# A change to a kernel

A Trainium2 kernel in raw Bass. Each change is traced through the code before it is run; then its result is given, and at the end why.

## The inputs

From the reference program:

~~~python
kernel_name = 'mk_xattn_ffn_d1_seqx_r8_8a40aa'
~~~

The reference program's inputs, by name, type and shape:

~~~text
x: float32 [4, 256, 128]
ctx_768: float32 [4, 256, 96]
L0_xattn_q_w: float32 [128, 128]
L0_xattn_q_b: float32 [128]
L0_xattn_kv_w: float32 [96, 256]
L0_xattn_kv_b: float32 [256]
L0_xattn_proj_w: float32 [128, 128]
L0_xattn_proj_b: float32 [128]
L0_ffn_ln1_w: float32 [128]
L0_ffn_ln2_w: float32 [128]
L0_ffn_Wq: float32 [128, 128]
L0_ffn_bq: float32 [128]
L0_ffn_Wk: float32 [128, 32]
L0_ffn_bk: float32 [32]
L0_ffn_Wv: float32 [128, 32]
L0_ffn_bv: float32 [32]
L0_ffn_qn_w: float32 [8]
L0_ffn_kn_w: float32 [8]
L0_ffn_Wg: float32 [8, 8]
L0_ffn_bg: float32 [8]
L0_ffn_Wo: float32 [128, 128]
L0_ffn_bo: float32 [128]
L0_ffn_Wr: float32 [128, 8]
L0_ffn_br: float32 [8]
L0_ffn_W1: float32 [8, 128, 512]
L0_ffn_b1: float32 [8, 512]
L0_ffn_W2: float32 [8, 256, 128]
L0_ffn_b2: float32 [8, 128]
~~~

## The kernel

This version passes the check below. Parts that the changes do not touch are left out, as marked.

~~~python
import numpy as np
import concourse.bass as bass
from concourse import mybir
from contextlib import ExitStack
B, T, C = 4, 256, 128
CD = 96
H, HD = 16, 8
G = 4
E, HID = 8, 256
P = 128
TT = T // P
NT = B * TT
QKV = C + 2 * G * HD
NPART = 3
ROWS = NPART * NPART * HD
KROWS = 96
RING = 3
PRING = 4
UNITS, BEATS = 4, 8
SCALE = HD ** -0.5
NEWTON = 3
GROUPS = 2
# ... lines 23 to 25 left out
BIAS = 2 * HID + C
# ... lines 27 to 29 left out
N_I, N_IP, N_BEF = 0, P, 2 * P
NNUM = N_BEF + E * E
R_VB, R_PB, R_BQKV, R_BO, R_BR = 0, C, 2 * C, 2 * C + QKV, 3 * C + QKV
NROW = R_BR + E
def tuned(nc, x, ctxT, cols, rows, wq, wk, wv, wp, wqkv, wg, wo, wr, w1, w2, bias, ident, tri, rope,
# ... lines 35 to 39 left out
    with ctx:
        def sb(name, shape, dt=fp32):
            return ctx.enter_context(nc.sbuf_tensor(name, shape, dt))
# ... lines 43 to 46 left out
        X = sb("X", [P, NT, C])
        CT = sb("CT", [CD, B * T])
        COL = sb("COL", [P, NCOL])
        ROW = sb("ROW", [P, NROW])
        WQ, WK, WV = sb("WQ", [C, C]), sb("WK", [CD, C]), sb("WV", [CD, C])
        WP, WQKV = sb("WP", [C, C]), sb("WQKV", [C, QKV])
        WG, WO, WR = sb("WG", [C, C]), sb("WO", [C, C]), sb("WR", [C, E])
        W1 = sb("W1", [C, E, 2 * HID])
        W2 = sb("W2", [P, E, 2, C])
        BF = sb("BF", [E, BIAS])
        BPT = sb("BPT", [E, NPART, BIAS], bf16)
        BROW = sb("BROW", [KROWS, E * BIAS], bf16)
        ID = sb("ID", [P, P])
        IDB = sb("IDB", [P, P], bf16)
        TRI = sb("TRI", [P, P])
        TRIB = sb("TRIB", [P, 4, P], bf16)
        ROPE = sb("ROPE", [P, TT, 2, HD])
        REV = sb("REV", [P, E])
# ... lines 65 to 68 left out
        NUM = sb("NUM", [P, NNUM])
        BEFB = sb("BEFB", [P, P], bf16)
        ONEB = sb("ONEB", [P, P], bf16)
        XB = sb("XB", [P, NT, C])
        X1 = sb("X1", [P, NT, C])
        Z = sb("Z", [P, TT, C])
        ZB = sb("ZB", [P, NT, C])
        HR = sb("HR", [P, NT, 2, C])
# ... lines 77 to 79 left out
        XN = sb("XN", [P, TT, C])
        XNT = sb("XNT", [C, T])
        QKF = sb("QKF", [P, 2, T])
        R1 = sb("R1", [P, 2, T])
        PT = sb("PT", [P, NPART, 2, T], bf16)
        QA = [sb(f"QA{i}", [KROWS, H, T], bf16) for i in range(RING)]
        KA = [sb(f"KA{i}", [KROWS, H, T], bf16) for i in range(RING)]
        VA = [sb(f"VA{i}", [P, TT, H, 32]) for i in range(RING)]
        VB = [sb(f"VB{i}", [P, TT, G, 32]) for i in range(RING)]
        NEGM = sb("NEGM", [P, TT, H])
        MHL = sb("MHL", [P, 2, H, TT], bf16)
        MTS = sb("MTS", [2 * TT * H, P], bf16)
        EX = [sb(f"EX{i}", [P, 4 * T]) for i in range(PRING)]
        OS = sb("OS", [P, 2 * T])
        RC = sb("RC", [P, 16, 2])
        ON = sb("ON", [P, 16, 16])
        ONT = sb("ONT", [C, T])
        ST2 = sb("ST2", [P, TT, 6])
        MV2 = sb("MV2", [P, TT, 2])
        SM2 = sb("SM2", [P, 8, TT])
        HZ = sb("HZ", [P, TT, C])
        HT = sb("HT", [C, T])
        QKVS = sb("QKVS", [P, TT, QKV])
        NH2 = H + G
        SQ = sb("SQ", [P, TT, NH2 * HD])
        SSQ = sb("SSQ", [P, TT * NH2])
        RQ = sb("RQ", [P, TT * NH2])
# ... lines 107 to 118 left out
        OH = sb("OH", [P, NT, E], bf16)
# ... lines 120 to 150 left out
        ld = {k: sem(f"ld_{k}") for k in ("x0", "x1", "ctx", "cols", "rows", "id", "wqk", "wv", "wp", "wqkv",
                                          "tri", "rope", "wg", "wo", "wr", "w1", "w2", "bias", "rev", "num", "pad")}
        cst = sem("constants_ready")
        route_cst = sem("route_cst")
        bias_rows = sem("bias_rows")
        xb_ready = sem("xb_ready")
# ... lines 157 to 163 left out
        pv = sem("pv")
        mx_scores = sem("mx_scores")
        mx_taken = sem("mx_taken")
        mhl = sem("mhl")
        m_t = sem("m_t")
        mts = sem("mts")
        m_rows = [sem(f"m_rows{i}") for i in range(RING)]
# ... lines 171 to 174 left out
        xn_t = sem("xn_t")
# ... lines 176 to 183 left out
        stacked = [sem(f"stacked{i}") for i in range(RING)]
# ... lines 185 to 189 left out
        pj = sem("pj")
        x1 = sem("x1")
        mv2 = sem("mv2")
        rstd2 = sem("rstd2")
        hz = sem("hz")
        hz_t = sem("hz_t")
# ... lines 196 to 201 left out
        qn_t = sem("qn_t")
# ... lines 203 to 216 left out
        h_stored = [sem(f"h_stored{b}") for b in range(B)]
# ... lines 218 to 229 left out
        at_sb = sem("at_sb")
        y_ps = sem("y_ps")
        done = sem("done")
# ... lines 233 to 257 stand in the diff
                return k if i == A_V and has(k, B) else None
            for b in range(B):
                if BEATS * k + i == max(BEATS * b - BEATS // 2, 0) + step:
# ... lines 261 to 270 stand in the diff
                    return g
            return None
        def expert_steps(k, i):
            now = BEATS * k + i
            if now < LAST:
                return [(g, now - START[g]) for g in range(GROUPS) if -1 <= now - START[g] < ET + 3]
            return [(g, s) for g in range(GROUPS) for s in range(-1, ET + 3) if START[g] + s >= LAST]
# ... lines 278 to 284 left out
        def nbanks(e):
            return 16 if e < B else 12
        def bank_of(e, k):
            if e < B:
# ... lines 289 to 299 left out
        def _(sp):
            sp.dma_start(X[:, 0:TT, :], x[:, 0:TT, :]).then_inc(ld["x0"], 16)
            sp.dma_start(CT[:, :], ctxT).then_inc(ld["ctx"], 16)
            sp.dma_start(COL[:, :], cols).then_inc(ld["cols"], 16)
            sp.dma_start(WK[:, :], wk).then_inc(ld["wqk"], 16)
            sp.dma_start(WV[:, :], wv).then_inc(ld["wv"], 16)
            sp.dma_start(X[:, TT:NT, :], x[:, TT:NT, :]).then_inc(ld["x1"], 16)
            for i in range(RING):
                sp.dma_start(KA[i][ROWS:KROWS, :, :].rearrange("p h t -> p (h t)").bitcast(fp32),
                             ones_row.broadcast_to([KROWS - ROWS, H * T // 2])).then_inc(ld["pad"], 16)
                sp.dma_start(QA[i][ROWS:KROWS, :, :].rearrange("p h t -> p (h t)").bitcast(fp32),
                             zero_row.broadcast_to([KROWS - ROWS, H * T // 2])).then_inc(ld["pad"], 16)
            def stack(e):
                nk = H if e < B else G
                k_e = k_rows[e] if e < B else k2_rows[e - B]
                sp.wait_ge(part3, e + 1)
                for c in range(NPART):
                    sp.dma_start(q_rows[e, :, c].rearrange("i p t -> p i t"), PT[:, :, 0, :]).then_inc(q_out, 16)
                for c in range(NPART):
                    sp.dma_start(k_e[c].rearrange("j p t -> p j t"), PT[0:nk * HD, :, 1, :]).then_inc(k_out, 16)
                if e >= RING:
                    sp.wait_ge(scores, BEATS * (e - RING + 1))
                sp.wait_ge(q_out, 16 * NPART * (e + 1))
                sp.dma_start(QA[e % RING][0:ROWS, :, :].rearrange("p h t -> p (h t)"),
                             q_rows[e].rearrange("i j (d h) t -> (i j d) (h t)", h=H)).then_inc(stacked[e % RING], 16)
# ... lines 325 to 333 stand in the diff
                at_row = T * (b % (B // GROUPS))
                sp.dma_start(h_rows[b // (B // GROUPS)][at_row:at_row + T].rearrange("(t p) c -> p t c", p=P),
                             HR[:, TT * b:TT * b + TT, :, :].rearrange("p t a c -> p t (a c)"))\
                    .then_inc(h_stored[b], 16)
            sp.wait_ge(scattered, 16 * NET)
        @block.gpsimd
        def _(pool):
            n = [0]
            def link(ins):
                n[0] += 1
                ins.then_inc(pool_step, 1)
                pool.wait_ge(pool_step, n[0])
            def rsqrt(out_, in_, w, mult, eps):
                link(pool.tensor_scalar(out_, in_, mult, eps, ALU.mult, ALU.add))
# ... lines 348 to 350 left out
            pool.tensor_scalar(QBS[:, :], COL[:, C_QB:C_QB + 1], SCALE, None, ALU.mult).then_inc(cst, 1)
            pool.tensor_scalar(QNS[:, :], COL[:, C_QN:C_QN + 1], SCALE, None, ALU.mult).then_inc(cst, 1)
            pool.tensor_scalar(BGH[:, :], COL[:, C_BG:C_BG + 1], 0.5, None, ALU.mult).then_inc(cst, 1)
            def ln1_rstd(b):
                pool.wait_ge(mv1, b + 1)
                if b:
                    pool.wait_ge(xn, b)
                rsqrt_last = rsqrt(SM1[:, 0, :], MV1[:, :, 1], TT, 1.0, 1e-5)
                rsqrt_last.then_inc(rstd1, 1)
            def split_rest(e):
                pool.wait_ge(part1, e + 1)
                pool.tensor_tensor(R1[:, :, :], QKF[:, :, :], PT[:, 0, :, :], ALU.subtract).then_inc(rest1, 1)
                pool.wait_ge(rest1, e + 1)
# ... lines 364 to 399 stand in the diff
                    pool.wait_ge(hz, b)
                pool.tensor_tensor(SM2[:, 2:4, :], SM2[:, 0:2, :],
# ... lines 402 to 405 left out
                for t in range(TT):
                    link(pool.tensor_scalar(Z[:, t, :], X1[:, TT * b + t, :],
                                            MV2[:, t, 0:1], SM2[:, 2, t:t + 1], ALU.subtract, ALU.mult))
                pool.tensor_tensor(ZB[:, TT * b:TT * b + TT, :], Z[:, :, :],
                                   ROW[:, None, R_BO:R_BO + C].broadcast_to([P, TT, C]), ALU.add)\
                    .then_inc(z_ready, 1)
            def head_squares(b):
                pool.wait_ge(qkvs, b + 1)
                if b:
                    pool.wait_ge(ssq, b)
                pool.tensor_tensor(SQ[:, :, :], QKVS[:, :, 0:NH2 * HD], QKVS[:, :, 0:NH2 * HD], ALU.mult)\
                    .then_inc(sq, 1)
                if b >= RING:
                    pool.wait_ge(pv, BEATS * (B + b - RING + 1))
                for s in range(2):
                    pool.tensor_copy(
                        VB[b % RING][:, :, :, 8 * s:8 * s + 8].rearrange("p k (r s) c -> p k r s c", s=2)[:, :, :, s, :],
                        QKVS[:, :, NH2 * HD:QKV].rearrange("p k (r s c) -> p k r s c", s=2, c=HD)[:, :, :, s, :])\
                        .then_inc(vb, 1)
            def rms3(b):
                pool.wait_ge(ss3, b + 1)
                if b:
                    pool.wait_ge(h2, b)
                rsqrt(SS3[:, 1, :], SS3[:, 0, :], TT, 1.0 / C, 1e-6).then_inc(rstd3, 1)
            def causal(e, i):
                u, kt = i // 2, i % 2
                w = T if kt == 0 else P
                g = BEATS * e + i
# ... lines 434 to 437 left out
            gathered_in_slots = [[] for _ in range(GROUPS)]
# ... lines 439 to 442 left out
            def gather(g, j):
                if j == 0:
                    pool.wait_ge(idx, g + 1)
                    if g:
                        pool.wait_ge(pv, BEATS * NE)
                    for b in range(B * g // GROUPS, B * (g + 1) // GROUPS):
# ... lines 449 to 452 left out
            def scatter(g, j):
                pool.wait_ge(done, ET * g + j + 1)
                pool.indirect_dma_start(out, bass.IndirectOffsetOnAxis(IDX[g][:, 1, j:j + 1], 0),
                                        rows_of(ET * g + j, C, 2 * C), None, bounds_check=B * T - 1, oob_is_err=False)\
                    .then_inc(scattered, 16)
# ... lines 458 to 464 stand in the diff
                        causal(*now)
                    b = at("qkv", k, i)
# ... lines 467 to 469 left out
                    if b:
                        split_rest(b)
                    b = at("qn_t", k, i)
                    if b is not None:
                        split_rest(b + 4)
                    b = at("pj", k, i)
                    if b is not None:
                        ln2_rstd(b)
                    b = at("wo", k, i)
                    if b is not None:
                        pool.wait_ge(xp, b + 1)
# ... lines 481 to 488 stand in the diff
                            gather(g, j)
                    for g, s in expert_steps(k, i):
                        if has_tile(s - 3):
                            scatter(g, s - 3)
            for j in range(ET):
                if j not in gathered_in_slots[GROUPS - 1]:
                    gather(GROUPS - 1, j)
            for g, s in expert_steps(SLOTS, 0):
# ... lines 497 to 499 left out
        def _(act):
            n = [0]
            def link(ins):
                n[0] += 1
                ins.then_inc(act_step, 1)
                act.wait_ge(act_step, n[0])
# ... lines 506 to 523 stand in the diff
                    act.wait_ge(k_out, 16 * NPART * e)
                act.wait_ge(qkf, e + 1)
                act.activation(PT[:, 0, :, :], QKF[:, :, :], ACT.Copy).then_inc(part1, 1)
                act.wait_ge(rest1, e + 1)
                act.activation(PT[:, 1, :, :], R1[:, :, :], ACT.Copy).then_inc(part2, 1)
            def expert_step(g, s):
# ... lines 530 to 536 left out
                if has_tile(s):
# ... lines 538 to 541 left out
                    act.activation(TJ[n % 2][:, :], U[n % 2][:, HID:2 * HID], ACT.Tanh, scale=0.5).then_inc(tj, 1)
# ... lines 543 to 546 left out
            for k in range(SLOTS):
                for i in range(BEATS):
                    if attention_at(k, i):
                        e, beat = attention_at(k, i)
                        g = BEATS * e + beat
                        w = 4 * T if e < B or beat % 2 == 0 else 4 * P
                        act.wait_ge(scores, g + 1)
                        if g >= PRING:
                            act.wait_ge(pv, g - PRING + 1)
                        act.activation(EX[g % PRING][:, 0:w], S[g % 2][:, 0:w], ACT.Exp).then_inc(probs, 1)
                    b = at("o_sb", k, i)
                    if b is not None:
                        act.wait_ge(pv, BEATS * (b + 1))
# ... lines 560 to 567 stand in the diff
                        act.activation(MTS[:, :], MSB[0:2 * TT * H, 0:P], ACT.Copy).then_inc(mts, 1)
                        act.wait_ge(mts, e + 1)
                        for part in range(2):
                            r = ROWS + part
                            act.dma_start(QA[e % RING][r:r + 1, :, :].rearrange("p h (q t) -> p (h q) t", q=TT),
                                          MTS[part * TT * H:(part + 1) * TT * H, :]).then_inc(m_rows[e % RING], 16)
                    b = project_at(k, i, A_STATS)
                    if b is not None:
                        act.wait_ge(xn_t, b + 1)
# ... lines 577 to 580 left out
                    if b is not None:
                        act.wait_ge(qk_ps, b + 1)
                        act.wait_ge(cst, 1)
# ... lines 584 to 586 left out
                        act.activation(QKF[:, 1, :], MS[:, T:2 * T], ACT.Identity,
                                       bias=COL[:, C_KB:C_KB + 1]).then_inc(qkf, 1)
                        split(b)
                    b = at("hz_t", k, i)
                    if b is not None:
                        act.wait_ge(hz_t, b + 1)
# ... lines 593 to 596 left out
                    if b is not None:
                        act.wait_ge(qn_t, b + 1)
                        qkf_free(b + 4)
                        act.activation(QKF[:, 0, :], MS[:, 0:T], ACT.Copy, scale=QNS[:, :])
                        act.activation(QKF[0:G * HD, 1, :], MS[0:G * HD, T:2 * T], ACT.Copy,
                                       scale=COL[0:G * HD, C_KN:C_KN + 1]).then_inc(qkf, 1)
                        split(b + 4)
                    b = at("wo", k, i)
# ... lines 605 to 616 left out
                            act.wait_ge(lg_ps, b)
                        act.activation(H2T[:, :], MS[:, 0:T], ACT.Copy,
                                       scale=COL[:, C_LN2:C_LN2 + 1]).then_inc(h2t, 1)
# ... lines 620 to 628 stand in the diff
                    b = at("gate", k, i)
                    if b is not None:
                        act.wait_ge(gate_ps, b + 1)
# ... lines 632 to 634 left out
                        act.activation(TH[:, :], MS[:, 0:T], ACT.Tanh, bias=BGH[:, :], scale=0.5).then_inc(th, 1)
                    for g, s in expert_steps(k, i):
                        expert_step(g, s)
            for g, s in expert_steps(SLOTS, 0):
                expert_step(g, s)
        @block.vector
        def _(dve):
            n = [0]
            def link(ins):
                n[0] += 1
                ins.then_inc(dve_step, 1)
                dve.wait_ge(dve_step, n[0])
# ... lines 647 to 653 left out
            def maxima(e, k):
                heads, q, w = bank_of(e, k)
                g = banks_before(e) + k
                if k == 0 and e:
                    dve.wait_ge(mhl, e)
                dve.wait_ge(mx_scores, g + 1)
                dve.tensor_reduce(out=NEGM[:, q, heads[0]:heads[-1] + 1],
                                  in_=MX[g % 2][:, 0:len(heads) * w].rearrange("p (h t) -> p h t", t=w),
                                  axis=AX.X, op=ALU.max, negate=True).then_inc(mx_taken, 1)
            def minus_maxima(e):
                dve.wait_ge(mx_taken, banks_before(e + 1))
                if e:
                    dve.wait_ge(m_t, e)
                link(dve.tensor_copy(MHL[:, 0, :, :], NEGM[:, :, :].rearrange("p q h -> p h q")))
                dve.tensor_tensor(MHL[:, 1, :, :], NEGM[:, :, :].rearrange("p q h -> p h q"), MHL[:, 0, :, :],
                                  ALU.subtract).then_inc(mhl, 1)
            def values(b):
                dve.wait_ge(v_ps, b + 1)
                dve.wait_ge(va_zero, 4 * (b % RING) + 2)
                dve.wait_ge(ld["rows"], 16)
                if b >= RING:
                    dve.wait_ge(pv, BEATS * (b - RING + 1))
# ... lines 676 to 686 left out
            def route(g):
                oh_ = OH[:, GT_ * g:GT_ * g + GT_, :]
                number = NUM[:, N_I:N_I + P]
                if g == 0:
                    dve.wait_ge(ld["num"], 16)
# ... lines 692 to 724 left out
            def indices(g):
# ... lines 726 to 731 left out
                dve.tensor_scalar(IDX[g][:, 1, :], IDF[:, 1, :], float(SKIP), None, ALU.add).then_inc(idx, 1)
            def expert_step(g, s):
                if has_tile(s):
# ... lines 735 to 738 left out
                    dve.scalar_tensor_tensor(AJ[n % 2][:, :], TJ[n % 2][:, :], 1.0, U[n % 2][:, 0:HID],
                                             ALU.add, ALU.mult).then_inc(aj, 1)
# ... lines 741 to 746 left out
                if has_tile(s - 2):
                    n = ET * g + s - 2
                    dve.wait_ge(y_ps, n + 1)
                    dve.scalar_tensor_tensor(rows_of(n, C, 2 * C), Y, 0.5, rows_of(n, C, 2 * C),
                                             ALU.mult, ALU.add).then_inc(done, 1)
            for k in range(SLOTS):
                for i in range(BEATS):
                    b = project_at(k, i, A_STATS)
                    if b is not None:
                        dve.wait_ge(ld["x1" if b else "x0"], 16)
# ... lines 757 to 766 stand in the diff
                        if b:
                            dve.wait_ge(xn_t, b)
                        for t in range(TT):
                            last = dve.tensor_scalar(XN[:, t, :], X[:, TT * b + t, :], MV1[:, t, 0:1],
                                                     SM1[:, 0, t:t + 1], ALU.subtract, ALU.mult)
# ... lines 772 to 774 left out
                    b = at("qkv", k, i)
                    if b is not None:
# ... lines 777 to 780 left out
                        dve.tensor_tensor(QKVS[:, :, :], MS[:, 0:TT * QKV].rearrange("p (t c) -> p t c", t=TT),
                                          ROW[:, None, R_BQKV:R_BQKV + QKV].broadcast_to([P, TT, QKV]), ALU.add)                            .then_inc(qkvs, 1)
                        dve.wait_ge(qkvs, b + 1)
                        dve.wait_ge(ld["rope"], 16)
# ... lines 785 to 794 left out
                    if b is not None:
                        dve.wait_ge(sq, b + 1)
                        dve.tensor_reduce(out=SSQ[:, :], in_=SQ[:, :, :].rearrange("p t (c h) -> p t h c", c=HD),
                                          axis=AX.X, op=ALU.add).then_inc(ssq, 1)
# ... lines 799 to 808 left out
                        if b:
                            dve.wait_ge(qn_t, b)
# ... lines 811 to 813 left out
                        dve.tensor_tensor(QN[:, :, C:C + G * HD].rearrange("p t (c h) -> p t c h", c=HD),
                                          ROT[:, :, :, H:NH2],
                                          rq_[:, :, None, H:NH2].broadcast_to([P, TT, HD, G]), ALU.mult).then_inc(qn, 1)
                    b = at("wo", k, i)
                    if b is not None:
# ... lines 819 to 824 left out
                        dve.scalar_tensor_tensor(XP[:, :, :], MS[:, 0:T].rearrange("p (t c) -> p t c", t=TT), 0.5,
                                                 ZB[:, TT * b:TT * b + TT, :], ALU.mult, ALU.add).then_inc(xp, 1)
# ... lines 827 to 833 left out
                    if b is not None:
# ... lines 835 to 840 left out
                        dve.wait_ge(ld["rev"], 16)
# ... lines 842 to 844 left out
                        dve.tensor_tensor(OH[:, TT * b:TT * b + TT, :], REV[:, None, :].broadcast_to([P, TT, E]),
                                          MXL[:, 1, :, None].broadcast_to([P, TT, E]), ALU.is_equal).then_inc(oh, 1)
                    b = at("o_t", k, i)
                    if b is not None:
# ... lines 849 to 853 left out
                        dve.tensor_tensor(ON[:, :, :].rearrange("p a (s c) -> p a s c", s=2),
                                          v[:, :, 0:16].rearrange("p a (s c) -> p a s c", s=2),
                                          RC[:, :, :, None].broadcast_to([P, 16, 2, HD]), ALU.mult).then_inc(on, 1)
                    b = at("pj", k, i)
                    if b is not None:
                        dve.wait_ge(pj, b + 1)
                        dve.wait_ge(xb_ready, 1)
                        if b:
                            dve.wait_ge(z_ready, b)
                        dve.tensor_tensor(X1[:, TT * b:TT * b + TT, :],
                                          MS[:, 0:T].rearrange("p (t c) -> p t c", t=TT),
                                          XB[:, TT * b:TT * b + TT, :], ALU.add).then_inc(x1, 1)
                        dve.wait_ge(x1, b + 1)
                        link(statistics(X1[:, TT * b:TT * b + TT, :], ST2, MV2))
                        var = MV2[:, :, 1]
                        link(dve.tensor_scalar(SM2[:, 1, :], var, 1e-5, 1e-6, ALU.add, ALU.mult))
                        dve.tensor_scalar(SM2[:, 0, :], var, 1e-5, None, ALU.add)
                        dve.tensor_tensor(SM2[:, 1, :], SM2[:, 1, :], var, ALU.add).then_inc(mv2, 1)
                    b = at("hz", k, i)
                    if b is not None:
                        dve.wait_ge(rstd2, b + 1)
                        if b:
                            dve.wait_ge(hz_t, b)
                        for t in range(TT):
                            last = dve.tensor_scalar(HZ[:, t, :], X1[:, TT * b + t, :], MV2[:, t, 0:1],
                                                     SM2[:, 3, t:t + 1], ALU.subtract, ALU.mult)
                        last.then_inc(hz, 1)
                    b = at("gate", k, i)
                    if b is not None:
# ... lines 883 to 885 left out
                        dve.scalar_tensor_tensor(GT[:, :], TH[:, :], 1.0, ONT[:, :], ALU.add, ALU.mult)                            .then_inc(gated, 1)
# ... lines 887 to 894 left out
            for g, s in expert_steps(SLOTS, 0):
                expert_step(g, s)
        @block.tensor
        def _(pe):
            last_reader = [None]
            def take_misc(reader, count):
                if last_reader[0]:
                    pe.wait_ge(*last_reader[0])
                last_reader[0] = (reader, count)
# ... lines 904 to 909 left out
            def score_beat(e, i):
                u, kt = i // 2, i % 2
                g = BEATS * e + i
                if i == 0:
                    pe.wait_ge(m_rows[e % RING], 32 * ring_uses(e))
                    if e == B:
                        pe.wait_ge(ld["tri"], 16)
# ... lines 917 to 929 left out
            def max_bank(e, k):
                heads, q, w = bank_of(e, k)
                g = banks_before(e) + k
                if k == 0:
                    pe.wait_ge(stacked[e % RING], 32 * ring_uses(e))
                    if e == 0:
                        pe.wait_ge(ld["pad"], 32 * RING)
                if g >= 2:
                    pe.wait_ge(mx_taken, g - 1)
                qa, ka, m = QA[e % RING], KA[e % RING], MX[g % 2]
                causal = e >= B
                for n_, h in enumerate(heads):
                    last = mm(m[:, w * n_:w * n_ + w], qa[:, h, P * q:P * q + P], ka[:, h if e < B else h // 4, 0:w],
                              stop=not causal, skip_group_check=causal, start=not causal or n_ == 0)
                if causal:
                    if e == B and k == 0:
                        pe.wait_ge(cst, 8)
                    nh = len(heads)
                    last = mm(m[:, 0:nh * w].rearrange("p (h t) -> p h t", t=w)[:, :, w - P:w], IDB[:, :],
                              TRIB[:, 0:nh, :], start=False, skip_group_check=True)
                last.then_inc(mx_scores, 1)
            def pv_beat(e, i):
                u, kt = i // 2, i % 2
                g = BEATS * e + i
                r, s = u // 2, u % 2
                if i == 0:
                    if e < B:
                        pe.wait_ge(va, e + 1)
                    else:
                        pe.wait_ge(vb, 2 * (e - B + 1))
                    if e:
                        pe.wait_ge(o_sb, e)
                if e < B:
                    pe.wait_ge(probs, g + 1)
                else:
                    pe.wait_ge(masked, g - BEATS * B + 1)
                w, q0 = (T, 0) if e < B or kt == 0 else (P, P)
                for j in range(4):
                    V_ = VA[e % RING][:, kt, 4 * u + j, :] if e < B else VB[(e - B) % RING][:, kt, u, :]
                    last = mm(O[32 * j:32 * j + 32, T * r + q0:T * r + q0 + w], V_,
                              EX[g % PRING][:, w * j:w * j + w], start=s == 0 and kt == 0, stop=s == 1 and kt == 1,
                              tile_position=(0, 32 * j), skip_group_check=True)
                last.then_inc(pv, 1)
            def rank_tokens(g):
                if g == 0:
                    pe.wait_ge(route_cst, 2)
                    pe.wait_ge(mx_taken, banks_before(NE))
                else:
                    pe.wait_ge(places, g)
                pe.wait_ge(oh, B * (g + 1) // GROUPS)
                rank = MX[0][:, 0:GT_ * E].rearrange("p (t e) -> p t e", e=E)
                mm(rank, BEFB[:, :], OH[:, GT_ * g:GT_ * g + GT_, :], stop=False, skip_group_check=True)
                for t in range(GT_):
                    oh_ = OH[:, GT_ * g + t:GT_ * g + t + 1, :]
                    if t < GT_ - 1:
                        later = GT_ - 1 - t
                        mm(rank[:, t + 1:GT_, :], ONEB[:, :], oh_.broadcast_to([P, later, E]), start=False,
                           skip_group_check=True)
                    last = mm(MX[0][:, GT_ * E:GT_ * E + E], ONEB[:, :], oh_[:, 0, :], start=False,
# ... lines 989 to 1005 left out
            def expert_step(g, s):
                if s == -1:
                    load_expert(g, 0)
                    load_expert(g, 1)
                    if g == 0:
                        pe.wait_ge(ld["w1"], 16)
                        pe.wait_ge(ld["w2"], 16)
                        pe.wait_ge(bias_rows, 16 * NPART)
                        pe.wait_ge(probs, BEATS * NE)
# ... lines 1015 to 1039 left out
                if has_tile(s - 2):
# ... lines 1041 to 1044 left out
                    else:
                        pe.wait_ge(o_sb, NE)
                    mm(Y, ONEB[0:KROWS, :], BROW[:, bass.ds(expert[n] * BIAS + 2 * HID, C)], stop=False)
                    for c in range(2):
                        last = mm(Y, AT[n % 2][:, P * c:P * c + P],
                                  W2F[:, bass.ds(expert[n] * (2 * C) + C * c, C)], start=False, stop=c == 1)
# ... lines 1051 to 1067 stand in the diff
                    if attention_at(k, i, 2):
                        pv_beat(*attention_at(k, i, 2))
                    b = project_at(k, i, A_STATS)
                    if b is not None:
                        if b == 0:
                            pe.wait_ge(ld["id"], 16)
                        take_misc(xnt, b + 1)
                        pe.wait_ge(xn, b + 1)
                        transposes(xn_t, XN)
                    b = project_at(k, i, A_QK)
                    if b is not None:
# ... lines 1079 to 1081 left out
                        take_misc(qkf, b + 1)
                        mm(MS[:, 0:T], WQ[:, :], XNT[:, :])
                        mm(MS[:, T:2 * T], WK[:, :], CT[:, T * b:T * b + T]).then_inc(qk_ps, 1)
                    if project_at(k, i, A_V) is not None:
                        if k == 0:
                            pe.wait_ge(ld["wv"], 16)
                        take_misc(va, k + 1)
# ... lines 1089 to 1091 left out
                    b = at("hz_t", k, i)
                    if b is not None:
                        take_misc(ht, b + 1)
                        pe.wait_ge(hz, b + 1)
# ... lines 1096 to 1102 stand in the diff
                            last = mm(MS[:, QKV * t:QKV * t + QKV], HT[:, P * t:P * t + P], WQKV[:, :])
                        last.then_inc(qkv_ps, 1)
                    b = at("qn_t", k, i)
                    if b is not None:
                        take_misc(qkf, b + B + 1)
                        pe.wait_ge(qn, b + 1)
                        for t in range(TT):
                            nc.tensor.transpose(MS[:, P * t:P * t + P], QN[:, t, 0:C], ID[:, :])
                            last = nc.tensor.transpose(MS[0:G * HD, T + P * t:T + P * t + P],
                                                       QN[:, t, C:C + G * HD], ID[:, :])
                        last.then_inc(qn_t, 1)
                    b = at("wo", k, i)
                    if b is not None:
                        take_misc(xp, b + 1)
                        pe.wait_ge(gated, b + 1)
                        if b == 0:
                            pe.wait_ge(ld["wo"], 16)
# ... lines 1120 to 1128 left out
                    if b is not None:
                        if b == 0:
                            pe.wait_ge(ld["wr"], 16)
                        take_misc(oh, b + 1)
                        pe.wait_ge(h2t, b + 1)
                        for t in range(TT):
                            last = mm(MS[:, E * t:E * t + E], H2T[:, P * t:P * t + P], WR[:, :])
                        last.then_inc(lg_ps, 1)
                    b = at("o_t", k, i)
                    if b is not None:
                        take_misc(on, b + 1)
# ... lines 1140 to 1146 left out
                    if b is not None:
                        take_misc(ont, b + 1)
                        pe.wait_ge(on, b + 1)
                        for t in range(TT):
                            last = nc.tensor.transpose(MS[:, P * t:P * t + P],
                                                       ON[:, 8 * t:8 * t + 8, :].rearrange("p a c -> p (a c)"), ID[:, :])
# ... lines 1153 to 1159 stand in the diff
                        for t in range(TT):
                            last = mm(MS[:, C * t:C * t + C], ONT[:, P * t:P * t + P], WP[:, :])
# ... lines 1162 to 1168 stand in the diff
                        mm(MS[:, 0:T], WG[:, :], ONT[:, :]).then_inc(gate_ps, 1)
                    g = routing(k, i)
                    if g is not None:
# ... lines 1172 to 1177 left out
            for g, s in expert_steps(SLOTS, 0):
                expert_step(g, s)
_INS = ("x", "ctxT", "cols", "rows", "wq", "wk", "wv", "wp", "wqkv", "wg", "wo", "wr", "w1", "w2", "bias",
        "ident", "tri", "rope", "revs", "numbers", "ones_row", "zero_row")
def rope_table():
# ... lines 1183 to 1185 left out
    return np.stack([np.concatenate([c, c], 1), np.concatenate([-s, s], 1)], 1)
def layout(x, ctx_768, L0_xattn_q_w, L0_xattn_q_b, L0_xattn_kv_w, L0_xattn_kv_b, L0_xattn_proj_w,
# ... lines 1188 to 1209 left out
    rows = np.concatenate([L0_xattn_kv_b[C:], L0_xattn_proj_b, joint(L0_ffn_bq, L0_ffn_bk, L0_ffn_bv), L0_ffn_bo,
                           L0_ffn_br])[None, :].astype(f)
    wg = np.zeros((C, C), f)
# ... lines 1213 to 1253 left out
~~~

## The check

Each version is built for the chip and then run in the instruction-level simulator with its race detector on. The run must end, and the outputs must be finite and agree with the reference within bounds. A version can fail by a data race, a semaphore race, a deadlock, NaN or inf, wrong values, a read of memory that it has not written, or a refusal by the build. The simulator fills memory that was never written with NaN and refuses most reads of bytes that still belong to an earlier tile.

## Change 1, to the kernel above

~~~diff
--- before.py
+++ after.py
@@ -233,25 +233,33 @@
         scattered = sem("scattered")
         block = ctx.enter_context(nc.Block())
         NE = 2 * B
-        SLOTS = NE + 4
+        SLOTS = NE + 5
+        PAUSE = 3
         def has(i, n=NE):
             return 0 <= i < n
-        AT1 = {"pj": 6, "hz": 7, "hz_t": 8, "qkv": 9, "norms": 10, "qn_t": 11}
+        AT1 = {"pj": 6, "hz": 7, "hz_t": 8, "qkv": 9, "norms": 10, "qn_t": 12}
         AT2 = {"gate": 6, "wo": 8, "h2": 9, "h2_t": 10, "router": 11}
         BOTH = {"o_sb": 3, "o_t": 4, "on_t": 5}
+        def start(e):
+            return BEATS * e + (PAUSE if e >= B else 0)
         def at(step, k, i):
             for table, first, n in ((AT1, 0, B), (AT2, B, B), (BOTH, 0, NE)):
                 if step in table:
-                    b, beat = divmod(BEATS * (k - 3 - first) + i - table[step], BEATS)
-                    return b if beat == 0 and has(b, n) else None
-        ROUTE = (9 * BEATS + 4, 11 * BEATS + 4)
-        START = (10 * BEATS + 3, 11 * BEATS + 8)
+                    for b in range(n):
+                        if BEATS * k + i == start(b + first) + 3 * BEATS + table[step]:
+                            return b
+                    return None
+        ROUTE = [start(B + B * (g + 1) // GROUPS - 1) + 3 * BEATS + AT2["router"] + 1 for g in range(GROUPS)]
+        START = (ROUTE[0] + 7, ROUTE[1] + 4)
         GATHER_LAG = 3
         LAST = SLOTS * BEATS
         LAG = 2
         def attention_at(k, i, behind=0):
-            g = BEATS * (k - 2) + i - LAG - behind
-            return divmod(g, BEATS) if 0 <= g < BEATS * NE else None
+            for e in range(NE):
+                beat = BEATS * k + i - behind - start(e) - 2 * BEATS - LAG
+                if 0 <= beat < BEATS:
+                    return e, beat
+            return None
         A_STATS, A_QK, A_V = 0, 1, 7
         def project_at(k, i, step):
             if step == A_V:
@@ -261,10 +269,16 @@
                     return b
             return None
         def banks_at(k, i):
-            if not has(k - 1):
-                return ()
-            n = nbanks(k - 1)
-            return range(n * i // BEATS, n * (i + 1) // BEATS)
+            for e in range(NE):
+                beat = BEATS * k + i - start(e) - BEATS
+                if 0 <= beat < BEATS:
+                    return e, list(range(nbanks(e) * beat // BEATS, nbanks(e) * (beat + 1) // BEATS))
+            return None, []
+        def maxima_done(k, i):
+            for e in range(NE):
+                if BEATS * k + i == start(e) + 2 * BEATS:
+                    return e
+            return None
         def routing(k, i, lag=0):
             for g in range(GROUPS):
                 if BEATS * k + i == ROUTE[g] + lag:
@@ -325,9 +339,23 @@
                 sp.wait_ge(k_out, 16 * NPART * (e + 1))
                 sp.dma_start(KA[e % RING][0:ROWS, 0:nk, :].rearrange("p h t -> p (h t)"),
                              k_e.rearrange("i j (d h) t -> (i j d) (h t)", h=nk)).then_inc(stacked[e % RING], 16)
-            for k in range(SLOTS):
-                if has(k):
-                    stack(k)
+            sp.dma_start(TRI[:, :], tri).then_inc(ld["tri"], 16)
+            sp.dma_start(WP[:, :], wp).then_inc(ld["wp"], 16)
+            sp.dma_start(WQKV[:, :], wqkv).then_inc(ld["wqkv"], 16)
+            sp.dma_start(ROPE[:, :, :, :], rope).then_inc(ld["rope"], 16)
+            stack(0)
+            sp.dma_start(WG[:, :], wg).then_inc(ld["wg"], 16)
+            sp.dma_start(WO[:, :], wo).then_inc(ld["wo"], 16)
+            sp.dma_start(WR[:, :], wr).then_inc(ld["wr"], 16)
+            sp.dma_start(REV[:, :], revs.broadcast_to([P, E])).then_inc(ld["rev"], 16)
+            sp.dma_start(BF[:, :], bias).then_inc(ld["bias"], 16)
+            sp.dma_start(NUM[:, :], numbers.broadcast_to([P, NNUM])).then_inc(ld["num"], 16)
+            stack(1)
+            stack(2)
+            sp.dma_start(W1[:, :, :], w1).then_inc(ld["w1"], 16)
+            sp.dma_start(W2[:, :, :, :], w2).then_inc(ld["w2"], 16)
+            for e in range(RING, NE):
+                stack(e)
             for b in range(B):
                 sp.wait_ge(h2, b + 1)
                 sp.wait_ge(rr, b + 1)
@@ -364,36 +392,42 @@
                 pool.wait_ge(part2, e + 1)
                 pool.tensor_tensor(PT[:, 2, :, :], R1[:, :, :], PT[:, 1, :, :], ALU.subtract).then_inc(part3, 1)
             ln1_rstd(0)
+            split_rest(0)
+            ln1_rstd(1)
             pool.wait_ge(ld["id"], 16)
             pool.tensor_copy(IDB[:, :], ID[:, :]).then_inc(cst, 1)
-            nv = 0
-            for i in range(RING):
+            def zero_values(i):
                 for V_, nh in ((VA[i], H), (VB[i], G)):
                     link(pool.memset(V_[:, :, :, :], 0.0))
                     v = V_[:, :, :, :].rearrange("p k (r s j) c -> p (k r) s j c", s=2, j=nh // 4)
                     for s in range(2):
                         pool.memset(v[:, :, s, :, 16 + s:17 + s], 1.0).then_inc(va_zero, 1)
-            split_rest(0)
-            pool.wait_ge(ld["tri"], 16)
-            for j in range(4):
-                pool.tensor_copy(TRIB[:, j, :], TRI[:, :]).then_inc(cst, 1)
-            pool.wait_ge(ld["x0"], 16)
-            pool.wait_ge(ld["x1"], 16)
-            pool.wait_ge(ld["rows"], 16)
-            pool.tensor_tensor(XB[:, :, :], X[:, :, :],
-                               ROW[:, None, R_PB:R_PB + C].broadcast_to([P, NT, C]), ALU.add).then_inc(xb_ready, 1)
-            pool.tensor_scalar(BEFB[:, :], TRI[:, :], -1.0, 1.0, ALU.mult, ALU.min).then_inc(route_cst, 1)
-            pool.memset(ONEB[:, :], 1.0).then_inc(route_cst, 1)
-            def bias_parts():
-                link(pool.memset(BROW[:, :], 0.0))
-                pool.wait_ge(ld["bias"], 16)
-                link(pool.tensor_scalar(BF[:, 2 * HID:BIAS], BF[:, 2 * HID:BIAS], 2.0, None, ALU.mult))
-                link(pool.tensor_copy(BPT[:, 0, :], BF[:, :]))
-                link(pool.tensor_tensor(BF[:, :], BF[:, :], BPT[:, 0, :], ALU.subtract))
-                link(pool.tensor_copy(BPT[:, 1, :], BF[:, :]))
-                link(pool.tensor_tensor(BPT[:, 2, :], BF[:, :], BPT[:, 1, :], ALU.subtract))
-                for c in range(NPART):
-                    pool.dma_start(BROW[c:c + 1, :], BPT[:, c, :]).then_inc(bias_rows, 16)
+            def causal_masks():
+                pool.wait_ge(ld["tri"], 16)
+                for j in range(4):
+                    pool.tensor_copy(TRIB[:, j, :], TRI[:, :]).then_inc(cst, 1)
+            def projected_bias():
+                pool.wait_ge(ld["x0"], 16)
+                pool.wait_ge(ld["x1"], 16)
+                pool.wait_ge(ld["rows"], 16)
+                pool.tensor_tensor(XB[:, :, :], X[:, :, :],
+                                   ROW[:, None, R_PB:R_PB + C].broadcast_to([P, NT, C]), ALU.add).then_inc(xb_ready, 1)
+            def routing_constants():
+                pool.tensor_scalar(BEFB[:, :], TRI[:, :], -1.0, 1.0, ALU.mult, ALU.min).then_inc(route_cst, 1)
+                pool.memset(ONEB[:, :], 1.0).then_inc(route_cst, 1)
+            def bias_part(step):
+                if step == 0:
+                    link(pool.memset(BROW[:, :], 0.0))
+                elif step == 1:
+                    pool.wait_ge(ld["bias"], 16)
+                    link(pool.tensor_scalar(BF[:, 2 * HID:BIAS], BF[:, 2 * HID:BIAS], 2.0, None, ALU.mult))
+                elif step % 2 == 0:
+                    link(pool.tensor_copy(BPT[:, step // 2 - 1, :], BF[:, :]))
+                elif step < 2 * NPART:
+                    link(pool.tensor_tensor(BF[:, :], BF[:, :], BPT[:, step // 2 - 1, :], ALU.subtract))
+                else:
+                    for c in range(NPART):
+                        pool.dma_start(BROW[c:c + 1, :], BPT[:, c, :]).then_inc(bias_rows, 16)
             def ln2_rstd(b):
                 pool.wait_ge(mv2, b + 1)
                 if b:
@@ -458,7 +492,7 @@
             for k in range(SLOTS):
                 for i in range(BEATS):
                     b = project_at(k, i, A_STATS)
-                    if b:
+                    if b is not None and b > 1:
                         ln1_rstd(b)
                     now = attention_at(k, i)
                     if now and now[0] >= B:
@@ -481,8 +515,12 @@
                         pool.tensor_tensor(HR[:, TT * b:TT * b + TT, 1, :], X1[:, TT * b:TT * b + TT, :],
                                            XP[:, :, :], ALU.add).then_inc(rr, 1)
                         rms3(b)
-                    if k == 2 and i == 4:
-                        bias_parts()
+                    once = {5: lambda: zero_values(0), 6: lambda: zero_values(1), 8: lambda: zero_values(2),
+                            9: projected_bias, 10: causal_masks, 11: routing_constants}.get(BEATS * k + i)
+                    if once:
+                        once()
+                    if k == 3:
+                        bias_part(i)
                     for g in range(GROUPS):
                         n0 = BEATS * k + i - ROUTE[g] - GATHER_LAG
                         for j in gathers_at(g, n0):
@@ -506,18 +544,6 @@
             act.dma_start(ID[:, :], ident).then_inc(ld["id"], 16)
             act.dma_start(WQ[:, :], wq).then_inc(ld["wqk"], 16)
             act.dma_start(ROW[:, :], rows.broadcast_to([P, NROW])).then_inc(ld["rows"], 16)
-            act.dma_start(TRI[:, :], tri).then_inc(ld["tri"], 16)
-            act.dma_start(WP[:, :], wp).then_inc(ld["wp"], 16)
-            act.dma_start(WQKV[:, :], wqkv).then_inc(ld["wqkv"], 16)
-            act.dma_start(ROPE[:, :, :, :], rope).then_inc(ld["rope"], 16)
-            act.dma_start(WG[:, :], wg).then_inc(ld["wg"], 16)
-            act.dma_start(WO[:, :], wo).then_inc(ld["wo"], 16)
-            act.dma_start(WR[:, :], wr).then_inc(ld["wr"], 16)
-            act.dma_start(REV[:, :], revs.broadcast_to([P, E])).then_inc(ld["rev"], 16)
-            act.dma_start(BF[:, :], bias).then_inc(ld["bias"], 16)
-            act.dma_start(NUM[:, :], numbers.broadcast_to([P, NNUM])).then_inc(ld["num"], 16)
-            act.dma_start(W1[:, :, :], w1).then_inc(ld["w1"], 16)
-            act.dma_start(W2[:, :, :, :], w2).then_inc(ld["w2"], 16)
             def split(e):
                 if e:
                     act.wait_ge(q_out, 16 * NPART * e)
@@ -560,8 +586,8 @@
                         if b:
                             act.wait_ge(o_t, b)
                         act.activation(OS[:, :], O[:, :], ACT.Copy).then_inc(o_sb, 1)
-                    if i == 0 and has(k - 2):
-                        e = k - 2
+                    e = maxima_done(k, i)
+                    if e is not None:
                         act.wait_ge(m_t, e + 1)
                         if e:
                             act.wait_ge(m_rows[(e - 1) % RING], 32 * ring_uses(e - 1))
@@ -620,9 +646,9 @@
                     b = at("on_t", k, i)
                     if b is not None:
                         act.wait_ge(on_t, b + 1)
-                        if 3 < k <= 7:
+                        if 0 < b <= B:
                             act.wait_ge(pj, b)
-                        elif k > 7:
+                        elif b > B:
                             act.wait_ge(gated, b - 4)
                             act.wait_ge(gate_ps, b - 4)
                         act.activation(ONT[:, :], MS[:, 0:T], ACT.Copy).then_inc(ont, 1)
@@ -757,10 +783,12 @@
                         if b:
                             dve.wait_ge(rstd1, b)
                         statistics(X[:, TT * b:TT * b + TT, :], ST, MV1).then_inc(mv1, 1)
-                    if i == 0 and has(k - 2):
-                        minus_maxima(k - 2)
-                    for kk in banks_at(k, i):
-                        maxima(k - 1, kk)
+                    e = maxima_done(k, i)
+                    if e is not None:
+                        minus_maxima(e)
+                    e, banks = banks_at(k, i)
+                    for kk in banks:
+                        maxima(e, kk)
                     b = project_at(k, i, A_STATS)
                     if b is not None:
                         dve.wait_ge(rstd1, b + 1)
@@ -1051,17 +1079,18 @@
                     last.then_inc(y_ps, 1)
             for k in range(SLOTS):
                 for i in range(BEATS):
-                    banks = list(banks_at(k, i))
+                    e, banks = banks_at(k, i)
                     for kk in banks[:1]:
-                        max_bank(k - 1, kk)
+                        max_bank(e, kk)
                     if attention_at(k, i):
                         score_beat(*attention_at(k, i))
                     for kk in banks[1:]:
-                        max_bank(k - 1, kk)
-                    if i == 0 and has(k - 2):
-                        take_misc(mts, k - 1)
-                        pe.wait_ge(mhl, k - 1)
-                        if k == 2:
+                        max_bank(e, kk)
+                    e = maxima_done(k, i)
+                    if e is not None:
+                        take_misc(mts, e + 1)
+                        pe.wait_ge(mhl, e + 1)
+                        if e == 0:
                             pe.wait_ge(cst, 4)
                         nc.tensor.transpose(MSB[0:2 * TT * H, 0:P], MHL[:, :, :, :].rearrange("p a h t -> p (a h t)"),
                                             IDB[:, :]).then_inc(m_t, 1)
@@ -1096,7 +1125,7 @@
                         transposes(hz_t, HZ)
                     b = at("qkv", k, i)
                     if b is not None:
-                        if k == 4:
+                        if b == 0:
                             pe.wait_ge(ld["wqkv"], 16)
                         take_misc(qkvs, b + 1)
                         for t in range(TT):
@@ -1153,7 +1182,7 @@
                         last.then_inc(on_t, 1)
                     b = at("pj", k, i)
                     if b is not None:
-                        if k == 3:
+                        if b == 0:
                             pe.wait_ge(ld["wp"], 16)
                         take_misc(x1, b + 1)
                         pe.wait_ge(ont, b + 1)
@@ -1162,7 +1191,7 @@
                         last.then_inc(pj, 1)
                     b = at("gate", k, i)
                     if b is not None:
-                        if k == 7:
+                        if b == 0:
                             pe.wait_ge(ld["wg"], 16)
                         take_misc(th, b + 1)
                         pe.wait_ge(ont, b + 5)
~~~

### Trace

1. Hunks in order.
   - Schedule: `SLOTS` goes 12 to 13, `PAUSE = 3`, `qn_t` 11 to 12; new `start(e)`; `at`, `ROUTE`, `START`, `attention_at` rebuilt.
   - `banks_at` now returns `(e, list)`; new `maxima_done`.
   - SP: constant loads (TRI to W2) interleaved with `stack(0..2)`, then `stack(3..7)`.
   - Pool prologue: `split_rest(0)` and `ln1_rstd(1)` early; VA/VB zeroing, XB, TRIB and BEFB/ONEB become functions; `bias_parts` is split into `bias_part(step)`.
   - Pool loop: `b > 1` for `ln1_rstd`; `once` table at steps 5 to 11; `bias_part(i)` at k == 3.
   - ACT: loads removed; `maxima_done`; `on_t` tests on b.
   - DVE and PE: `banks_at`/`maxima_done` use; first-use tests `b == 0`.

2. Schedule in numbers, step = 8k+i. `start` = 0, 8, 16, 24, 35, 43, 51, 59. Bank beats run at start+8..15, `maxima_done` at start+16, scores at start+18..25, pv at start+20..27. For e=3 scores are at 42..49; for e=4 they are at 53..60, pv at 55..62. The last pv is step 86, the last `router` is 59+35=94, and the loop has 104 steps, so every attention and `at` event fits. No two e overlap in a beat range.

3. SP loads. Does a consumer wait for a load queued behind something it feeds? TRI is issued before `stack(0)`; `causal_masks` waits for it at step 10. BF follows `stack(0)`, which needs `part3` 1, and that comes from `split_rest(0)` in the Pool prologue. W1 and W2 follow `stack(2)`, and PE needs them only at step 85. `sp.dma_start(TRI[:, :], tri).then_inc(ld["tri"], 16)` settles the earliest one.

4. Pool prologue. `ln1_rstd(1)` waits `mv1` 2 and `xn` 1. DVE does batch 0 at step 0 and the statistics of batch 1 at step 4, with `rstd1` 1 already given; nothing DVE does in steps 0 to 3 in the printed lines needs Pool further. The loop skips b = 0 and 1 by `if b is not None and b > 1`, so each batch gets one rstd.

5. Constants. `values(0)` waits `va_zero` 2 at step 7; `zero_values(0)` runs at Pool step 5 and increments VA twice, then VB twice, so 4i+2 still marks VA[i]. `cst` is 3, then IDB makes 4, then TRIB makes 8, matching the waits for 4 and 8. BEFB reads TRI at step 11, after the step 10 wait.

6. `bias_part`: steps 0..7 are memset, scale, copy to BPT 0, subtract BPT 0, copy to BPT 1, subtract BPT 1, copy to BPT 2, three DMAs. Indices `step // 2 - 1` give 0, 0, 1, 1, 2 for steps 2..6. Each is linked. The old code wrote BPT 2 straight from the difference; now it goes through BF in fp32 first, with the same rounding to bf16 after.

7. Stack for e=4: `qn_t(0)` at 36 gives `part3`, and `stack(4)` needs `scores` 16, reached by step 33. PE reads the stack at 43. For e=7 these are 60 and 67. There is no wait on a later step here.

8. Pool waits across the moved attention. AT1 events for b=0..3 use `start(b)` without the pause: `qkv` falls at 33, 41, 49, 57. Attention of e >= 4 has moved three steps later. `head_squares(b)` holds `if b >= RING: pool.wait_ge(pv, BEATS * (B + b - RING + 1))`. For b=3 that is 8*(4+3-3+1) = 40: all eight pv beats of e=4, because VB[0] is reused. When can pv reach 40?

9. `pv_beat` for e >= B first does `pe.wait_ge(masked, g - BEATS * B + 1)`. The masking is `causal(*now)` on Pool, called in the loop when `now[0] >= B`, at the beat from `attention_at(k, i)`. The increment lines of `causal` and the call line under Pool's `at("qkv", k, i)` are left out; the function is defined in Pool's block, and `head_squares` is Pool's only printed consumer of that event, supplying the `sq` and `vb` that DVE and PE wait for.

10. Old schedule at step 57: 57-16-2 = 39, so `now` = (4, 7). `causal(4, 7)` stands before the `qkv` part in Pool's step, so all eight maskings were issued before Pool waited for pv 40. PE could finish beats 32..39 and the wait closed, exactly on its edge.

11. New schedule at step 57: 57-35-16-2 = 4, so `now` = (4, 4). Pool has issued maskings for beats 0..4 of e=4, five in all. It then reaches `head_squares(3)` and waits pv >= 40. Beats 5, 6, 7 would be masked at Pool's steps 58, 59, 60, after this wait in the same instruction stream.

12. PE: `pv_beat(4, 5)` runs at step 60, g = 37, and waits `masked` >= 6. Only five can come. pv therefore stops at 37, three short of 40. Pool waits for PE and PE waits for Pool.

13. Could another route release Pool? Only `pv_beat` ends with `last.then_inc(pv, 1)`, one per beat: 32 for e=0..3 plus five is 37. The batch b=0..2 calls never take the ring branch, since RING is 3, so no earlier call catches this. The hunk that shifts `qn_t` leaves `qkv` at 9, and nothing in the diff changes the ring wait. The cycle does not depend on timing; it follows from program order alone.

14. Remaining places, briefly. Experts: START minus ROUTE is 7 and 4 as before (86-79, 99-95), and scores end at 84, before PE's `probs` 64 wait at 85. `on_t`: 0 < b <= 4 equals the old 3 < k <= 7. At steps 36, 44, 52 `qn_t` meets `o_t` on MS; PE takes them in order through `take_misc`, with ACT then DVE as readers, so the chain holds.

15. Weighing: the loads, constants and bias parts close. The one fault is the three-beat shift of causal attention against the unshifted `qkv(3)` on Pool, whose wait for pv 40 precedes maskings that pv 40 needs. It is met on every schedule, around step 57, before any output is scattered. The forecast is a deadlock; its residual uncertainty is the left-out lines of step 9.

Verdict before the run: it deadlocks (chance of passing: 4 in 100).

### Result

The version deadlocked.

~~~text
DeadlockException: Deadlock detected!
simulate(): machine quiescent with 31 timeline(s) still parked — deadlock:
  core 0 I-158: parked on SemWait { wait: SyncWait { sync_type: semaphore, id: 155, ant_name: Some("part3"), wait_mode: sem_ge_imm, wait_value: Some(8), wait_reg: None }, receive_overhead_ns: 0 }
  core 0 I-1734: parked on SemWait { wait: SyncWait { sync_type: semaphore, id: 133, ant_name: Some("mx_scores"), wait_mode: sem_ge_imm, wait_value: Some(92), wait_reg: None }, receive_overhead_ns: 7 }
  core 0 I-3032: parked on SemWait { wait: SyncWait { sync_type: semaphore, id: 131, ant_name: Some("masked"), wait_mode: sem_ge_imm, wait_value: Some(6), wait_reg: None }, receive_overhead_ns: 29 }
  core 0 I-365: parked on SemWait { wait: SyncWait { sync_type: semaphore, id: 132, ant_name: Some("pv"), wait_mode: sem_ge_imm, wait_value: Some(40), wait_reg: None }, receive_overhead_ns: 35 }
[cut]
~~~

## Trying a fix

Trace steps 8 to 13 found this fault. The cut message prints `pv` 40, which Pool wants in `head_squares(3)`, and `masked` 6, which PE wants for `pv_beat(4, 5)`. `mx_scores` 92 and `part3` 8 wait behind them. The `VB` copies must follow `causal(4, 7)`.

~~~diff
--- before.py
+++ after.py
@@ -450,4 +450,5 @@
                 pool.tensor_tensor(SQ[:, :, :], QKVS[:, :, 0:NH2 * HD], QKVS[:, :, 0:NH2 * HD], ALU.mult)\
                     .then_inc(sq, 1)
+            def copy_values(b):
                 if b >= RING:
                     pool.wait_ge(pv, BEATS * (B + b - RING + 1))
@@ -507,4 +508,5 @@
                     if b is not None:
                         split_rest(b + 4)
+                        copy_values(b)
                     b = at("pj", k, i)
                     if b is not None:
~~~

The copies now run at Pool steps 36, 44, 52 and 60. At 60, `causal(4, 7)` and `split_rest(7)` precede the wait for `pv` 40, so PE can reach its beat at step 62. The squares stay early for `norms`. `VB` is first read at step 55, and `vb` keeps its counts. The new risk is `QKVS`, read three steps longer: its rewrite at 41, 49 and 57 likely waits for `vb` in left-out lines. That risk is small. Chance of passing: 86 in 100.

The patched version passed the check.

The run confirms that the moved copies end the deadlock and raise no race on `QKVS`; that its rewrite waits for `vb` stays likely, since those lines are left out. The patched version was not run on a chip. The patch cures the fault: the wait that guards `VB[0]` stays. It gives up early copies for all four batches, though only the one for b=3 had to move.

## Why change 1 failed

The deciding rule is program order: each engine has its own instruction stream, as the Trainium skill's architecture page states, and a wait in it holds back the increments behind it. Before the change alignment protected the wait: Pool's `causal` for beat (4, 7) stood ahead of it in step 57. A chip would hang too (not run); the Trainium skill's page on debugging hangs lists unsatisfiable semaphore waits as a cause.

The trace in hindsight. Steps 8 to 12 decided it and hold against the message and the run.

Step 9 rested on left-out lines, the `masked` increment in `causal` and the call of `head_squares` in Pool's loop; the parked pair agrees with both. The message names no engine, and ACT's `o_sb` wait for e=4 is also for `pv` 40, but the patched version, which moves only the wait and the copies out of `head_squares`, bears the reading out. Step 10's account of the old order recounts correctly and explains why the earlier kernel passed on its edge.

The trace named no second fault, and the passing run shows none.

To carry over. When a schedule change delays one stage but not another on the same in-order engine, recompute for every wait on that engine, buffer-reuse waits included, whether anything it depends on is issued by that engine only after it. Here a three-beat pause put maskings behind a wait that needed them.
